# Layer 0: initialising the lanes of the per-graph neighbour sum by DMA from a zero tile, with the adjacency loads folded into the same sync-engine loop

A Trainium2 kernel in raw Bass, reviewed for correctness before it was run.

## The reference

~~~python
import numpy as np
import jax
import jax.numpy as jnp
def _softmax(x, axis=-1):
    return jax.nn.softmax(x, axis=axis)
def _gelu(x):
    return jax.nn.gelu(x, approximate=True)
def _silu(x):
    return jax.nn.silu(x)
def _sigmoid(x):
    return jax.nn.sigmoid(x)
def _layernorm(x, axis=-1, eps=1e-5):
    m = jnp.mean(x, axis=axis, keepdims=True)
    v = jnp.var(x, axis=axis, keepdims=True)
    return (x - m) / jnp.sqrt(v + eps)
def _scatter_add(tgt, idx, src, axis=0):
    return tgt.at[idx].add(src)
def _segment_sum(src, seg, n):
    return jax.ops.segment_sum(src, seg, n)
kernel_name = 'mk_adj_preln_d4_adj_64_6379af'
def setup_inputs(seed: int = 0):
    np.random.seed(seed)
    _w = jnp.asarray
    def _rec_inputs():
        import jax
        import jax.numpy as jnp
        _gk = jax.random.key(seed)
        x = -0.006082 + 1.001 * jax.random.normal(jax.random.fold_in(_gk, 1), (128, 128, 64), jnp.float32)
        _a = jax.random.bernoulli(jax.random.fold_in(_gk, 2), 0.0625, (128, 128, 128))
        _a = jnp.logical_or(_a, jnp.swapaxes(_a, -1, -2))
        _a = jnp.logical_or(_a, jnp.eye(128, dtype=bool))
        _af = _a.astype(jnp.float32)
        _af = _af * jax.random.uniform(jax.random.fold_in(_gk, 3), (128, 128, 128), jnp.float32, 0.05, 4.42607)
        adj = _af
        _nm = jnp.ones((128, 128), dtype=bool)
        nodemask = jnp.where(_nm, 1.0, 0.0).astype(jnp.float32)
        return x, adj, nodemask
    x, adj, nodemask = _rec_inputs()
    def _L0_gnn_setup():
        import jax, jax.numpy as jnp
        import numpy as np
        key = jax.random.key(seed)
        ks = jax.random.split(key, 6)
        B, N, F, H, O = (2, 512, 64, 192, 64)
        x = jax.random.normal(ks[0], (B, N, F), dtype=jnp.float32)
        adj = jax.random.normal(ks[1], (B, N, N), dtype=jnp.float32)
        W1 = jax.random.normal(ks[2], (2 * F, H), dtype=jnp.float32) * (1.0 / np.sqrt(2 * F))
        b1 = jax.random.normal(ks[3], (H,), dtype=jnp.float32) * 0.02
        W2 = jax.random.normal(ks[4], (H, O), dtype=jnp.float32) * (1.0 / np.sqrt(H))
        b2 = jax.random.normal(ks[5], (O,), dtype=jnp.float32) * 0.02
        return {'x': x, 'adj': adj, 'W1': W1, 'b1': b1, 'W2': W2, 'b2': b2}
    _L0_gnn_all = _L0_gnn_setup()
    _L0_gnn_in = {k: v for k, v in _L0_gnn_all.items() if k in ('W1', 'b1', 'W2', 'b2', )}
    del _L0_gnn_all
    def _L1_gnn_setup():
        import jax, jax.numpy as jnp
        import numpy as np
        NORM = 1.0
        def _glorot(key, shape):
            fan_in, fan_out = shape
            lim = float(np.sqrt(6.0 / (fan_in + fan_out)))
            return jax.random.uniform(key, shape, jnp.float32, -lim, lim)
        def _gcn_layer(h, adj, W, b):
            msg = h @ W + b
            agg = jnp.einsum('bij,bjd->bid', adj, msg) / NORM
            return jax.nn.relu(agg)
        key = jax.random.key(seed)
        ks = jax.random.split(key, 12)
        B, N = (8, 2048)
        latent, hidden, out_dim = (64, 128, 64)
        inp = {'latent_features': jax.random.normal(ks[0], (B, N, latent), jnp.float32), 'adjacency_matrix': jax.random.uniform(ks[1], (B, N, N), jnp.float32), 'node_mask': jnp.ones((B, N, 1), jnp.float32), 'W0': _glorot(ks[2], (latent, hidden)), 'b0': jnp.zeros((hidden,), jnp.float32), 'W1': _glorot(ks[3], (hidden, hidden)), 'b1': jnp.zeros((hidden,), jnp.float32), 'W2': _glorot(ks[4], (hidden, hidden)), 'b2': jnp.zeros((hidden,), jnp.float32), 'Wout': _glorot(ks[5], (hidden, out_dim)), 'bout': jnp.zeros((out_dim,), jnp.float32)}
        return inp
    _L1_gnn_all = _L1_gnn_setup()
    _L1_gnn_in = {k: v for k, v in _L1_gnn_all.items() if k in ('W0', 'b0', 'W1', 'b1', 'W2', 'b2', 'Wout', 'bout', )}
    del _L1_gnn_all
    def _L2_gnn_setup():
        import jax, jax.numpy as jnp
        import numpy as np
        B, N, D_IN, D_OUT = (16, 2048, 64, 64)
        BN_EPS = 1e-05
        key = jax.random.key(seed)
        k_x, k_adj, k_len, k_w = jax.random.split(key, 4)
        x = jax.random.normal(k_x, (B, N, D_IN), dtype=jnp.float32)
        adj_matrix = jax.random.uniform(k_adj, (B, N, N), dtype=jnp.float32)
        lengths = jax.random.randint(k_len, (B,), N // 2, N + 1)
        mask = (jnp.arange(N)[None, :] < lengths[:, None]).astype(jnp.float32)
        weight = jax.random.normal(k_w, (D_IN, D_OUT), dtype=jnp.float32) * np.sqrt(2.0 / (D_IN + D_OUT))
        bias = jnp.zeros((D_OUT,), dtype=jnp.float32)
        gamma = jnp.ones((D_OUT,), dtype=jnp.float32)
        beta = jnp.zeros((D_OUT,), dtype=jnp.float32)
        return {'x': x, 'adj_matrix': adj_matrix, 'mask': mask, 'weight': weight, 'bias': bias, 'gamma': gamma, 'beta': beta}
    _L2_gnn_all = _L2_gnn_setup()
    _L2_gnn_in = {k: v for k, v in _L2_gnn_all.items() if k in ('weight', 'bias', 'gamma', 'beta', )}
    del _L2_gnn_all
    def _L3_gnn_setup():
        import jax, jax.numpy as jnp
        import numpy as np
        B, N, H = (4, 512, 64)
        key = jax.random.key(seed)
        ks = jax.random.split(key, 11)
        s = 0.05
        return {'t': jnp.float32(0.5), 'h': jax.random.normal(ks[0], (B, N, H), dtype=jnp.float32), 'adjacency': jax.random.uniform(ks[1], (B, N, N), dtype=jnp.float32), 'W1': jax.random.normal(ks[2], (2 * H, H), dtype=jnp.float32) * s, 'b1': jax.random.normal(ks[3], (H,), dtype=jnp.float32) * s, 'W2': jax.random.normal(ks[4], (H, H), dtype=jnp.float32) * s, 'b2': jax.random.normal(ks[5], (H,), dtype=jnp.float32) * s, 'E1': jax.random.normal(ks[6], (2 * H, H), dtype=jnp.float32) * s, 'be1': jax.random.normal(ks[7], (H,), dtype=jnp.float32) * s, 'E2': jax.random.normal(ks[8], (H, 1), dtype=jnp.float32) * s, 'be2': jax.random.normal(ks[9], (1,), dtype=jnp.float32) * s}
    _L3_gnn_all = _L3_gnn_setup()
    _L3_gnn_in = {k: v for k, v in _L3_gnn_all.items() if k in ('t', 'W1', 'b1', 'W2', 'b2', 'E1', 'be1', 'E2', 'be2', )}
    del _L3_gnn_all
    return {
        "x": x,
        "adj": adj,
        "nodemask": nodemask,
        "L0_gnn_W1": _L0_gnn_in["W1"],
        "L0_gnn_b1": _L0_gnn_in["b1"],
        "L0_gnn_W2": _L0_gnn_in["W2"],
        "L0_gnn_b2": _L0_gnn_in["b2"],
        "L1_gnn_W0": _L1_gnn_in["W0"],
        "L1_gnn_b0": _L1_gnn_in["b0"],
        "L1_gnn_W1": _L1_gnn_in["W1"],
        "L1_gnn_b1": _L1_gnn_in["b1"],
        "L1_gnn_W2": _L1_gnn_in["W2"],
        "L1_gnn_b2": _L1_gnn_in["b2"],
        "L1_gnn_Wout": _L1_gnn_in["Wout"],
        "L1_gnn_bout": _L1_gnn_in["bout"],
        "L2_gnn_weight": _L2_gnn_in["weight"],
        "L2_gnn_bias": _L2_gnn_in["bias"],
        "L2_gnn_gamma": _L2_gnn_in["gamma"],
        "L2_gnn_beta": _L2_gnn_in["beta"],
        "L3_gnn_t": _L3_gnn_in["t"],
        "L3_gnn_W1": _L3_gnn_in["W1"],
        "L3_gnn_b1": _L3_gnn_in["b1"],
        "L3_gnn_W2": _L3_gnn_in["W2"],
        "L3_gnn_b2": _L3_gnn_in["b2"],
        "L3_gnn_E1": _L3_gnn_in["E1"],
        "L3_gnn_be1": _L3_gnn_in["be1"],
        "L3_gnn_E2": _L3_gnn_in["E2"],
        "L3_gnn_be2": _L3_gnn_in["be2"],
    }
def reference(x, adj, nodemask, L0_gnn_W1, L0_gnn_b1, L0_gnn_W2, L0_gnn_b2, L1_gnn_W0, L1_gnn_b0, L1_gnn_W1, L1_gnn_b1, L1_gnn_W2, L1_gnn_b2, L1_gnn_Wout, L1_gnn_bout, L2_gnn_weight, L2_gnn_bias, L2_gnn_gamma, L2_gnn_beta, L3_gnn_t, L3_gnn_W1, L3_gnn_b1, L3_gnn_W2, L3_gnn_b2, L3_gnn_E1, L3_gnn_be1, L3_gnn_E2, L3_gnn_be2):
    import jax
    import jax.numpy as jnp
    def _L0_gnn_ref(x, adj, W1, b1, W2, b2):
        import jax, jax.numpy as jnp
        import numpy as np
        F = x.shape[-1]
        mask = (adj > 0.0).astype(x.dtype)
        W1a, W1b = (W1[:F], W1[F:])
        xj_proj = x @ W1a
        diff = x[:, :, None, :] - x[:, None, :, :]
        h = jax.nn.relu(xj_proj[:, :, None, :] + diff @ W1b + b1)
        hm = jnp.einsum('bjkh,bjk->bjh', h, mask)
        deg = jnp.sum(mask, axis=-1)
        return hm @ W2 + deg[..., None] * b2
    def _L1_gnn_ref(latent_features, adjacency_matrix, node_mask, W0, b0, W1, b1, W2, b2, Wout, bout):
        import jax, jax.numpy as jnp
        import numpy as np
        NORM = 1.0
        def _glorot(key, shape):
            fan_in, fan_out = shape
            lim = float(np.sqrt(6.0 / (fan_in + fan_out)))
            return jax.random.uniform(key, shape, jnp.float32, -lim, lim)
        def _gcn_layer(h, adj, W, b):
            msg = h @ W + b
            agg = jnp.einsum('bij,bjd->bid', adj, msg) / NORM
            return jax.nn.relu(agg)
        h = _gcn_layer(latent_features, adjacency_matrix, W0, b0)
        h = _gcn_layer(h, adjacency_matrix, W1, b1)
        h = _gcn_layer(h, adjacency_matrix, W2, b2)
        return (h @ Wout + bout) * node_mask
    def _L2_gnn_ref(x, adj_matrix, mask, weight, bias, gamma, beta):
        import jax, jax.numpy as jnp
        import numpy as np
        B, N, D_IN, D_OUT = (16, 2048, 64, 64)
        BN_EPS = 1e-05
        y = jnp.matmul(adj_matrix, x) + x
        y = jnp.matmul(y, weight) + bias
        norm = jnp.linalg.norm(y, axis=2, keepdims=True)
        y = y / jnp.maximum(norm, 1e-12)
        m = mask[..., None]
        cnt = jnp.sum(mask)
        mean = jnp.sum(y * m, axis=(0, 1)) / cnt
        var = jnp.sum((y - mean) ** 2 * m, axis=(0, 1)) / cnt
        y = ((y - mean) / jnp.sqrt(var + BN_EPS) * gamma + beta) * m
        return jax.nn.relu(y)
    def _L3_gnn_ref(t, h, adjacency, W1, b1, W2, b2, E1, be1, E2, be2):
        import jax, jax.numpy as jnp
        import numpy as np
        B, N, H = (4, 512, 64)
        messages = jnp.einsum('bij,bjh->bih', adjacency, h)
        node_in = jnp.concatenate([h, messages], axis=-1)
        dh = jnp.tanh(node_in @ W1 + b1) @ W2 + b2
        hd = h.shape[-1]
        pi = h @ E1[:hd]
        pj = h @ E1[hd:]
        eh = jnp.tanh(pi[:, :, None, :] + pj[:, None, :, :] + be1)
        edge_updates = (eh @ E2)[..., 0] + be2[0]
        _ = adjacency + edge_updates
        return dh
    h = jnp.maximum(_layernorm(x, axis=-1), 0.0)
    x = x + _L0_gnn_ref(h, adj, L0_gnn_W1, L0_gnn_b1, L0_gnn_W2, L0_gnn_b2)
    h = jnp.maximum(_layernorm(x, axis=-1), 0.0)
    x = x + _L1_gnn_ref(h, adj, nodemask[..., None], L1_gnn_W0, L1_gnn_b0, L1_gnn_W1, L1_gnn_b1, L1_gnn_W2, L1_gnn_b2, L1_gnn_Wout, L1_gnn_bout)
    h = jnp.maximum(_layernorm(x, axis=-1), 0.0)
    x = x + _L2_gnn_ref(h, adj, nodemask, L2_gnn_weight, L2_gnn_bias, L2_gnn_gamma, L2_gnn_beta)
    h = jnp.maximum(_layernorm(x, axis=-1), 0.0)
    x = x + _L3_gnn_ref(L3_gnn_t, h, adj, L3_gnn_W1, L3_gnn_b1, L3_gnn_W2, L3_gnn_b2, L3_gnn_E1, L3_gnn_be1, L3_gnn_E2, L3_gnn_be2)
    return x
_drawn_inputs = setup_inputs
def setup_inputs(seed=0):
    import zlib
    import numpy as np
    out = dict(_drawn_inputs(seed))
    spreads = {'L1_gnn_b0': (0.0, 0.1),
     'L1_gnn_b1': (0.0, 0.755),
     'L1_gnn_b2': (0.0, 0.8),
     'L1_gnn_bout': (0.0, 0.8),
     'L2_gnn_bias': (0.0, 0.8),
     'L2_gnn_gamma': (1.0, 0.6),
     'L2_gnn_beta': (0.0, 0.8)}
    factors = {'L0_gnn_b1': 3.298,
     'L2_gnn_weight': 8.0,
     'L3_gnn_W1': 8.0,
     'L3_gnn_b1': 8.0,
     'L3_gnn_W2': 8.0,
     'L3_gnn_b2': 8.0}
    for name, (base, spread) in spreads.items():
        noise = np.random.default_rng([zlib.crc32(name.encode()), seed]).standard_normal(out[name].shape)
        drawn = base * np.exp(spread * noise) if base else spread * noise
        out[name] = jnp.asarray(drawn.astype(out[name].dtype))
    for name, factor in factors.items():
        out[name] = (out[name] * factor).astype(out[name].dtype)
    return out
~~~

## The kernel before

This version passed the check below.

Parts that the change does not touch are left out, as marked.

~~~python
import concourse.bass as bass
from concourse import mybir
from contextlib import ExitStack
F32 = mybir.dt.float32
F16 = mybir.dt.float16
I32 = mybir.dt.int32
ALU = mybir.AluOpType
ACT = mybir.ActivationFunctionType
AX = mybir.AxisListType
def gnn_stack_kernel(nc, a, out):
    B, N, F = a["x"].shape
    H = a["L0_gnn_W2"].shape[0]
    D1 = a["L1_gnn_W0"].shape[1]
    GS = 4
    NG = B // GS
    NI = NG // 2
    SU = 4
    SC = 2 * SU
    SS = 3
    SB = 2
    SW = 256
    MAXR = -(-N // SC)
    MINC = 2
    NC = MAXR - MINC
    MAXC = MAXR
    WHOLE = 1.5 * 2.0 ** 23
    EPS = 1e-5
    KEY = 257.0
    XC = 512
    NXC = B * F // XC
    GX = XC // F
    ctx = ExitStack()
    with ctx:
        def sb(name, shape, dt=F32):
            return ctx.enter_context(nc.sbuf_tensor(name, shape, dt))
        def sem(name):
            return ctx.enter_context(nc.semaphore(name))
# ... lines 38 to 89 left out
        rstd = sb("rstd", [N, B])
        nmr = sb("nmr", [N, B])
        adj_in = sb("adj_in", [N, 2, GS * N])
        sgn = sb("sgn", [N, GS * N], F16)
        mask = sb("mask", [N, 2, GS * N], F16)
        CH = SC * N
        work = sb("work", [N, 2 * (B * F + 4 * XC)], F16)
        y = work[:, 0:2 * B * F].bitcast(F32)
        tmp = work[:, 2 * B * F:].bitcast(F32).rearrange("p (a c) -> p a c", c=XC)
        places = [0]
        def place(size):
            places[0] += size
            assert places[0] <= 2 * (B * F + 4 * XC)
            return work[:, places[0] - size:places[0]]
        onehot = place(2 * CH)
        onehot2 = place(SS * N)
        rs = place(2 * GS * CH).rearrange("p (u q t j) -> p u q t j", u=2, q=GS, t=SC)
        rs2 = place(2 * GS * SS * N).rearrange("p (u q t j) -> p u q t j", u=2, q=GS, t=SS)
        hostT = place(4 * GS * N).bitcast(F32).rearrange("p (u j) -> p u j", u=2)
        rankT = place(GS * N)
        acc2 = place(4 * SS * H).bitcast(F32).rearrange("p (u c) -> p u c", u=2)
        onediff = sb("onediff", [N, 2 * CH], F16)
        host = sb("host", [N, 2, GS * N], F16)
        ranks2 = place(GS * N)
        degp = sb("degp", [N, GS])
        over = sb("over", [N, GS, NC])
        rounded = sb("rounded", [N, GS, NC])
        rows_or = sb("rows_or", [N, GS, NC], F16)
        nfull = sb("nfull", [N, GS])
        own = sb("own", [N, GS])
        left = sb("left", [N, GS])
        least = sb("least", [N, GS])
        whole = sb("whole", [N, GS])
        pieces = sb("pieces", [N, GS], F16)
        pad = sb("pad", [N, GS])
        start = sb("start", [N, GS])
        end = sb("end", [N, GS])
        shift = sb("shift", [N, GS])
        chunks = sb("chunks", [1, B], I32)
        neg_pad = sb("neg_pad", [N, 2, GS])
        h0 = sb("h0", [N, GS * F])
        hT0 = sb("hT0", [F + 1, 2, GS * N])
        ac32 = sb("ac32", [N, 4, 2 * H])
        ac_hi = sb("ac_hi", [N, 4, 2 * H], F16)
        ac_lo = sb("ac_lo", [N, 4, 2 * H], F16)
        acc = sb("acc", [N, 4, SU * H])
        hm2 = sb("hm2", [N, 2, 2 * N])
        hmTa = sb("hmTa", [N, 2, N])
        hmTb = sb("hmTb", [H - N + 1, 2, GS * N])
        SLOT = (1, 2, 4, 5)
        hn = onediff[:, 0:4 * 7 * F].bitcast(F32).rearrange("p (u f) -> p u f", u=2)
        msg = adj_in
        hid = acc[:, 0:2, 0:GS * N]
        upd = acc[:, 2:4, 0:GS * F]
        ss = sb("ss", [N, B])
        stat = acc[:, 2, GS * F:GS * F + 6 * F].rearrange("p (k f) -> p k f", f=F)
        slots = ctx.enter_context(nc.psum_tensor("slot_banks", [N, 4 * 512], F32))
        bank = [slots[:, n * 512:(n + 1) * 512] for n in range(4)]
        bank += [ctx.enter_context(nc.psum_tensor(f"bank{n}", [N, 512], F32)) for n in range(4, 8)]
# ... lines 149 to 199 left out
        ALL_W = 16 * len(loads)
        def load_adj(eng, g, p):
            eng.dma_start(adj_in[:, p, :].rearrange("i (b j) -> i b j", j=N), adj_v[:, ds(GS * g, GS), :])\
               .then_inc(s_adj[p], 16)
# ... lines 204 to 209 left out
        def layernorm_var(dve, n, cols=every):
# ... lines 211 to 216 left out
            v.scalar_tensor_tensor(out=dif[:, cols], in0=dif[:, cols], scalar=F / 4.0, in1=dif[:, cols],
                                   op0=ALU.mult, op1=ALU.mult).then_inc(s_lnstep, 1)
            dve.wait_ge(s_lnstep, 2 * n)
            v.tensor_tensor(var[:, cols], var[:, cols], dif[:, cols], ALU.add).then_inc(s_var64, 1)
        def layernorm_rstd(dve, n, cols=every):
# ... lines 222 to 225 left out
            v.scalar_tensor_tensor(out=nmr[:, cols], in0=msum[:, cols], scalar=-0.5, in1=rstd[:, cols],
                                   op0=ALU.mult, op1=ALU.mult).then_inc(s_ln, 1)
        def layernorm_scales(dve, n):
            layernorm_var(dve, n)
            layernorm_rstd(dve, n)
        def stats(b):
            return nc.vector.bn_stats(bn6[:, ds(b, 1), :].rearrange("p a t -> p (a t)"), x[:, ds(b * F, F)])
        s_adjTp = sem("adj_transposed")
        s_sg = sem("sign_made")
        s_mask = sem("mask_made")
        s_rank = sem("ranks_made")
        s_rs = sem("ranks_copied")
        s_deg = sem("degree_row_copied")
        s_dc = sem("degree_columns_made")
        s_rows = sem("rows_per_candidate_made")
        s_sum = sem("rows_per_candidate_summed")
        s_nop = sem("slot_count_step")
        s_degp = sem("degrees_copied")
        s_pieces = sem("pieces_counted")
        s_from = sem("rows_from_first_made")
        s_n = sem("slot_counts_ready")
        s_st = sem("first_host_rows_made")
        s_first = sem("first_host_rows_copied")
        s_host = sem("host_rows_ready")
        s_rkT = sem("transposed_ranks_made")
        s_rankT = sem("transposed_ranks_copied")
        s_hr = sem("host_ranks_made")
        s_hostT = sem("host_ranks_copied")
        s_rs2 = sem("host_slot_ranks_made")
        s_h = sem("h_normalised")
        s_hTp = sem("h_transposed")
        s_hT = sem("h_transpose_copied")
        s_AC = sem("AC_product_made")
        s_hi = sem("AC_high_part_made")
        s_lo = sem("AC_low_part_made")
        s_acc0 = sem("sum_initialised")
        s_G = sem("onehot_chunk_made")
        s_D = sem("onehot_difference_made")
        s_G2 = sem("shared_onehot_made")
        s_seed = sem("second_half_seeded")
        s_done = [sem(f"own_half{k}_gathered") for k in range(2)]
        s_free = [sem(f"own_half{k}_summed") for k in range(2)]
        s_done2 = sem("shared_slots_gathered")
        s_free2 = sem("shared_slots_cut")
        s_half = sem("neighbour_sums_paired")
        s_hm = sem("neighbour_sum_ready")
        s_T = sem("sum_transposed")
        s_hmT = sem("sum_transpose_copied")
        s_W2 = sem("layer0_update_made")
        s_x0 = sem("x_updated_layer0")
        s_bn0 = sem("layer1_stats_made")
        pT, pU, pSmall = bank[6][:, 0:2 * N], bank[7][:, 0:F], bank[7][:, F:F + GS * NC]
        pA3, pDeg, pH, pAC = bank[5], bank[4], bank[4], bank[6]
        def unit(pair, first, count):
            return slots[:, pair * SU * SW:(pair + 1) * SU * SW].rearrange("p (t c) -> p t c", c=SW)[:, first:first + count, 0:H]
        def known(v):
            return isinstance(v, int)
        def pe_adj(pe, g, p, use):
            pe.wait_ge(s_adj[p], use * 16 + 16)
            pe.wait_ge(s_hostT, g)
            for q in range(GS):
                last = nc.tensor.transpose(pA3[:, q * N:(q + 1) * N], adj_in[:, p, q * N:(q + 1) * N], ident[:, :])
            last.then_inc(s_adjTp, 1)
        def pe_h(pe, g):
            for q in range(GS):
# ... lines 291 to 336 left out
        def pe_transpose_sum(pe, b, g, p, q):
            pe.wait_ge(s_hm, b + 1)
            pe.wait_ge(s_hostT, g + 1)
            if not (known(b) and b + 4 > B):
# ... lines 341 to 348 left out
            for t in range(2):
                nc.tensor.matmul(pT[:, N:2 * N], acc[:, q, t * H + N:t * H + 2 * N], ident[:, :], start=(t == 0),
                                 stop=False, is_transpose=True)
            nc.tensor.matmul(pT[:, N:2 * N], hm2[:, q % 2, N:2 * N], part, start=False, stop=True).then_inc(s_T, 1)
        def pe_update(pe, b, g, p, q):
            pe.wait_ge(s_hmT, b + 1)
# ... lines 355 to 382 left out
        def pe_slots(pe, b, g, u, q, regs, first_done, halfway, between):
# ... lines 384 to 389 left out
            pe.wait_ge(s_lo, b + 1)
            pe.wait_ge(s_n, g + 1)
            n = pe.value_load(chunks[0:1, ds(b, 1)], min_val=1, max_val=NC + 1)
            at = next_chunk()
# ... lines 394 to 413 left out
            pe.wait_ge(s_G2, b + 1)
            pe_gathers(q % 2, SS, lambda t: onehot2[:, t * N:(t + 1) * N], q).then_inc(s_done2, 1)
        def around(i, body, *more):
            for u in range(2):
                g = 2 * i + u
                for q in range(GS):
                    nxt = None if known(g) and g == NG - 1 else g + 1
                    body(8 * i + 4 * u + q, g, u, q, nxt, 1 - u, i if u == 0 else i + 1)
        def all_iterations(eng, body, prefetch_back_edge=False):
            around(0, body)
            with nc.Fori(1, NI - 1, engines=bass.OrderedEngineSet([eng.engine]),
# ... lines 425 to 432 left out
        def act_adj(act, g, p):
            act.wait_ge(s_adjTp, g + 1)
            nc.scalar.activation(adjT[:, ds(g * (GS * N), GS * N)], pA3[:, :], ACT.Copy)
            nc.scalar.activation(sgn[:, :], pA3[:, :], ACT.Sign).then_inc(s_sg, 1)
            act.wait_ge(s_sg, g + 1)
            nc.scalar.activation(mask[:, p, :], sgn[:, :], ACT.Relu).then_inc(s_mask, 1)
        def act_hT(act, g, p):
            act.wait_ge(s_hTp, g + 1)
            nc.scalar.activation(hT0[0:F, p, :], pH[0:F, :], ACT.Copy).then_inc(s_hT, 1)
        def act_h(act, g):
            act.wait_ge(s_hTp, g)
            for q in range(GS):
                last = nc.scalar.activation(h0[:, q * F:(q + 1) * F], x[:, ds((g * GS + q) * F, F)], ACT.Relu,
                                            bias=nmr[:, ds(g * GS + q, 1)], scale=rstd[:, ds(g * GS + q, 1)])
            last.then_inc(s_h, 1)
        def act_rank(act, g, p, first, count):
            act.wait_ge(s_rank, g + 1)
            for t in range(first, first + count):
                last = nc.scalar.activation(rs[:, p, :, t, :], pA3[:, :].rearrange("p (q j) -> p q j", q=GS),
                                            ACT.Copy, bias=-float(t))
            if first + count == SC:
                last.then_inc(s_rs, 1)
# ... lines 455 to 463 left out
            nc.scalar.activation(ranks2, pA3[:, :], ACT.Copy)
            nc.scalar.activation(hostT[:, p, :], pH[:, :], ACT.Copy, scale=-1.0).then_inc(s_hostT, 1)
        def act_host_slots(act, g, p):
            act.wait_ge(s_hostT, g + 1)
            for t in range(SS):
                last = nc.scalar.activation(rs2[:, p, :, t, :], ranks2.rearrange("p (q j) -> p q j", q=GS),
                                            ACT.Copy, bias=-float(t))
            last.then_inc(s_rs2, 1)
        def act_degrees(act, g, p, updates):
            act.wait_ge(s_rank, g + 1)
            if updates is not None:
                act.wait_ge(s_W2, updates)
            nc.scalar.activation(hmTb[F:F + 1, p, :], pDeg[F:F + 1, :], ACT.Copy).then_inc(s_deg, 1)
        def act_ac(act, b, q):
            act.wait_ge(s_AC, b + 1)
            if not (known(b) and b < 2):
                act.wait_ge(s_acc0, b - 1)
            if not (known(b) and b < 4):
                act.wait_ge(s_lo, b - 3)
            nc.scalar.activation(ac32[:, q, :], pAC[:, 0:2 * H], ACT.Copy)
            nc.scalar.activation(ac_hi[:, q, :], pAC[:, 0:2 * H], ACT.Copy).then_inc(s_hi, 1)
        def act_pads(act, b, g, p, q):
            act.wait_ge(s_n, g + 1)
            act.wait_ge(s_hi, b + 1)
            if not (known(b) and b < 4):
                act.wait_ge(s_hm, b - 3)
            nc.scalar.activation(acc[:, q, :].rearrange("p (t h) -> p t h", t=SU),
                                 ac32[:, q, 0:H].unsqueeze(1).broadcast_to([N, SU, H]), ACT.Relu,
                                 scale=neg_pad[:, p, q:q + 1]).then_inc(s_acc0, 1)
        def act_shared(act, b, q):
            if not (known(b) and b < 2):
                act.wait_ge(s_hm, b - 1)
            act.wait_ge(s_done2, b + 1)
            nc.scalar.activation(acc2[:, q % 2, :].rearrange("p (t h) -> p t h", t=SS), unit(q % 2, 0, SS),
                                 ACT.Relu, scale=-1.0).then_inc(s_free2, 1)
        def act_seed(act, b, q):
            act.wait_ge(s_hi, b + 1)
            act.wait_ge(s_free2, b)
            nc.scalar.activation(unit((q + 1) % 2, 0, SU), ac32[:, q, 0:H].unsqueeze(1).broadcast_to([N, SU, H]),
                                 ACT.Copy).then_inc(s_seed, 1)
        def act_sum(act, b, p, q):
            act.wait_ge(s_T, b + 1)
            nc.scalar.activation(hmTa[:, q % 2, :], pT[:, 0:N], ACT.Copy, scale=unscale[:, 0:1])
            nc.scalar.activation(hmTb[0:H - N, p, q * N:(q + 1) * N], pT[0:H - N, N:2 * N], ACT.Copy,
                                 scale=unscale[0:H - N, 0:1]).then_inc(s_hmT, 1)
        def dve_rows(dve, g):
            v = nc.vector
            dve.wait_ge(s_dc, g + 1)
            v.scalar_tensor_tensor(out=over[:, :, :], in0=pSmall[:, 0:GS].unsqueeze(2).broadcast_to([N, GS, NC]),
                                   scalar=1.0 / SS, in1=cand[:, :].unsqueeze(1).broadcast_to([N, GS, NC]),
                                   op0=ALU.mult, op1=ALU.subtract).then_inc(s_nop, 1)
            v.tensor_scalar(degp[:, :], pSmall[:, 0:GS], float(SS - 1), None, ALU.add).then_inc(s_degp, 1)
            dve.wait_ge(s_nop, 9 * g + 1)
            v.tensor_scalar(rounded[:, :, :], over[:, :, :], 1.0 / SS, WHOLE, ALU.max, ALU.add).then_inc(s_nop, 1)
            dve.wait_ge(s_nop, 9 * g + 2)
            v.tensor_scalar(rows_or[:, :, :], rounded[:, :, :], WHOLE, None, ALU.subtract).then_inc(s_rows, 1)
        def dve_full(dve, g):
            v = nc.vector
            dve.wait_ge(s_sum, g + 1)
            v.tensor_scalar(over[:, :, :], pSmall.rearrange("p (q c) -> p q c", q=GS), float(N), None, ALU.is_gt)\
             .then_inc(s_nop, 1)
        def dve_count_full(dve, g):
# ... lines 526 to 528 left out
        def dve_own(dve, g):
            v = nc.vector
            dve.wait_ge(s_nop, 9 * g + 4)
            v.tensor_scalar(chunks[:, ds(g * GS, GS)], nfull[0:1, :], 1.0, None, ALU.add)
            v.tensor_scalar(own[:, :], nfull[:, :], float(SC), float(SC * MINC), ALU.mult, ALU.add).then_inc(s_nop, 1)
        def dve_left(dve, g):
            v = nc.vector
            dve.wait_ge(s_degp, g + 1)
            dve.wait_ge(s_nop, 9 * g + 5)
            v.tensor_tensor(left[:, :], degp[:, :], own[:, :], ALU.subtract).then_inc(s_nop, 1)
        def dve_pieces(dve, g):
            v = nc.vector
            dve.wait_ge(s_nop, 9 * g + 6)
            v.tensor_scalar(least[:, :], left[:, :], float(SS - 1), -1.0, ALU.max, ALU.add).then_inc(s_nop, 1)
            dve.wait_ge(s_nop, 9 * g + 7)
            v.tensor_scalar(whole[:, :], least[:, :], 1.0 / SS, WHOLE, ALU.mult, ALU.add).then_inc(s_nop, 1)
            dve.wait_ge(s_nop, 9 * g + 8)
            v.tensor_scalar(pieces[:, :], whole[:, :], WHOLE, None, ALU.subtract).then_inc(s_pieces, 1)
        def dve_pads(dve, g, p):
            v = nc.vector
            dve.wait_ge(s_pieces, g + 1)
            v.scalar_tensor_tensor(out=pad[:, :], in0=pieces[:, :], scalar=-float(SS), in1=left[:, :],
                                   op0=ALU.mult, op1=ALU.add).then_inc(s_nop, 1)
        def dve_neg_pads(dve, g, p):
            v = nc.vector
            dve.wait_ge(s_nop, 9 * g + 9)
            v.tensor_scalar(neg_pad[:, p, :], pad[:, :], -float(SS - 1), 1.0 / SU, ALU.add, ALU.mult).then_inc(s_n, 1)
        def dve_first_rows(dve, g, p):
            dve.wait_ge(s_st, g + 1)
            dve.wait_ge(s_host, g)
            nc.vector.tensor_copy(start[:, :], pSmall[:, 0:GS])
            nc.vector.tensor_tensor(end[:, :], pSmall[:, 0:GS], pieces[:, :], ALU.add)
            nc.vector.scalar_tensor_tensor(out=shift[:, :], in0=pSmall[:, 0:GS], scalar=float(SS), in1=own[:, :],
                                           op0=ALU.mult, op1=ALU.subtract).then_inc(s_first, 1)
        def dve_from_first(dve, g, p):
            dve.wait_ge(s_first, g + 1)
            for q in range(GS):
                last = nc.vector.tensor_scalar(host[:, p, q * N:(q + 1) * N], row16[:, :], start[:, q:q + 1], None,
                                               ALU.is_ge)
            last.then_inc(s_from, 1)
        def dve_host_rows(dve, g, p):
            dve.wait_ge(s_from, g + 1)
            for q in range(GS):
                rows = host[:, p, q * N:(q + 1) * N]
                last = nc.vector.scalar_tensor_tensor(out=rows, in0=row16[:, :], scalar=end[:, q:q + 1], in1=rows,
                                                      op0=ALU.is_lt, op1=ALU.mult)
            last.then_inc(s_host, 1)
        def dve_onehot(dve, ranks, key, pos):
            dve.reg_alu(pos, pos, CH, ALU.bitwise_xor)
            at = dve.snap(pos, min_val=0, max_val=CH)
            nc.vector.tensor_scalar(onehot[:, ds(at, CH)], ranks.rearrange("p t j -> p (t j)"),
# ... lines 580 to 588 left out
        def dve_half(k, q):
            sums = acc[:, q, :].rearrange("p (t h) -> p t h", t=SU)
            nc.vector.scalar_tensor_tensor(out=sums, in0=unit((q + k) % 2, 0, SU), scalar=0.0, in1=sums,
                                           op0=ALU.min, op1=ALU.add).then_inc(s_free[k], 1)
        def dve_slots(dve, b, g, u, q, regs, gap, halfway, middle, beside, summed, late):
# ... lines 594 to 611 left out
            if not (known(b) and b == B - 1):
                g1, p1, q1 = group_of(b, g, u, q, -1)
                dve.wait_ge(s_n, g1 + 1)
                dve.reg_load(count_reg, chunks[0:1, ds(b + 1, 1)])
            halfway()
# ... lines 617 to 638 left out
        def pool_low(pool, b, q):
            pool.wait_ge(s_hi, b + 1)
            nc.gpsimd.tensor_tensor(ac_lo[:, q, :], ac32[:, q, :], ac_hi[:, q, :], ALU.subtract)\
              .then_inc(s_lo, 1)
        def pool_sum(pool, b, g, q, total, first):
            pool.wait_ge(s_n, g + 1)
            n = pool.value_load(chunks[0:1, ds(b, 1)], min_val=1, max_val=NC + 1)
            pool.reg_add(total, total, n)
            pool.wait_ge(s_free2, b + 1)
            if not (known(b) and b == B - 1):
                pool.reg_add(first, total, 1)
                pool.wait_ge(s_D, first)
            else:
                pool.reg_add(first, total, B)
                pool.wait_ge(s_free[1], first)
            nc.gpsimd.tensor_tensor(acc[:, q, 0:2 * H], acc[:, q, 0:2 * H], acc[:, q, 2 * H:4 * H], ALU.add)
            shared = acc2[:, q % 2, :]
            nc.gpsimd.tensor_tensor(shared[:, 0:H], shared[:, 0:H], shared[:, H:2 * H], ALU.add).then_inc(s_half, 1)
            pool.wait_ge(s_half, b + 1)
            nc.gpsimd.tensor_tensor(hm2[:, q % 2, 0:H], shared[:, 0:H], shared[:, 2 * H:3 * H], ALU.add).then_inc(s_hm, 1)
        with nc.Block() as block:
            @block.sync
            def _(sp):
                load_adj(sp, 0, 0)
                for n in range(4):
                    sp.dma_start(x3[:, 32 * n:32 * n + 32, :], x_v[:, 32 * n:32 * n + 32, :]).then_inc(s_x[n], 16)
                load_adj(sp, 1, 1)
                for dst, src in loads:
                    sp.dma_start(dst, src).then_inc(s_w, 16)
                with sp.Fori(1, NI) as i:
                    for p in range(2):
                        sp.wait_ge(s_adjTp, 2 * i + p - 1)
                        load_adj(sp, 2 * i + p, p)
            @block.tensor
            def _(pe):
                regs = [pe.alloc_register(f"pe_{r}")
                        for r in ("own_chunk", "own_chunk_before", "onehot_place", "difference")]
                pe.reg_mov(regs[0], 0)
                pe.reg_mov(regs[2], 0)
                pe.reg_mov(regs[3], 0)
                pe.wait_ge(s_const, 1)
                pe_adj(pe, 0, 0, 0)
                pe_degrees(pe, 0, 0)
                pe_rank(pe, 0, 0)
                pe_sum_rows(pe, 0)
                pe.wait_ge(s_w0, ALL_W0)
                nc.tensor.transpose(bank[0][:, 0:N], nm_in[:, :], ident[:, :]).then_inc(s_nmT, 1)
                pe_first_rows(pe, 0)
                pe_rank_nodes(pe, 0, 0)
                pe.wait_ge(s_nm, 1)
                nc.tensor.matmul(bank[1][:, 0:B], ones[:, :], nm[:, :], start=True, stop=True).then_inc(s_cnt, 1)
                pe_host_ranks(pe, 0, 0)
                pe.wait_ge(s_h, 1)
                pe.wait_ge(s_hostT, 1)
                pe_h(pe, 0)
                pe_ac(pe, 0, 0, 0, 0)
                pe_ac(pe, 1, 0, 0, 1)
                def step(b, g, u, q, nxt, p, use):
                    def first_done():
                        if not (known(b) and b + 2 >= B):
                            pe_ac(pe, b + 2, *group_of(b, g, u, q, -2))
                    def halfway():
                        if nxt is not None:
                            if q == 0:
                                pe_adj(pe, nxt, p, use)
                            if q == 1:
                                pe.wait_ge(s_h, nxt + 1)
# ... lines 706 to 731 left out
            def _(act):
# ... lines 733 to 749 left out
                act_pads(act, 0, 0, 0, 0)
                def step(b, g, u, q, nxt, p, use):
                    if not (known(b) and b == 0):
                        act_shared(act, b - 1, (q + 3) % GS)
# ... lines 754 to 785 left out
            def _(dve):
# ... lines 787 to 856 left out
                layernorm_var(dve, 2, halves[1])
                dve.wait_ge(s_n, 1)
                dve.reg_load(regs[4], chunks[0:1, 0:1])
                def step(b, g, u, q, nxt, p, use):
                    def halfway():
                        if not (known(b) and b < 2):
# ... lines 863 to 881 left out
                    def late():
                        if nxt is not None:
                            if q == 0:
                                dve_rows(dve, nxt)
                            if q == 1:
                                dve_pieces(dve, nxt)
                            if q == 2:
                                dve_from_first(dve, nxt, p)
                        if known(b) and b == 0:
                            layernorm_rstd(dve, 2, halves[1])
                    def gap():
                        if not (known(b) and b < 3):
                            dve_updated_stats(dve, b - 2)
                    dve_slots(dve, b, g, u, q, regs, gap, halfway, middle, beside, summed, late)
                all_iterations(dve, step, prefetch_back_edge=True)
                for b in range(B - 2, B):
                    dve_update(dve, b)
                for b in range(B - 2, B):
                    dve_updated_stats(dve, b)
                dve.wait_ge(s_x0, B)
                stats(B - 1).then_inc(s_bn0, 1)
            @block.gpsimd
            def _(pool):
                g = nc.gpsimd
                g.memset(ident[:, :], 0.0)
                g.memset(ident16[:, :], 0.0)
                g.memset(before16[:, :], 1.0)
                g.memset(rankw[:, :], 1.0).then_inc(s_pstep, 1)
                pool.wait_ge(s_pstep, 1)
                for m in (ident, ident16):
                    g.affine_select(out=m[:, :], in_=m[:, :], compare_op=ALU.not_equal, fill=1.0,
                                    base=0, pattern=[[-1, N]], channel_multiplier=1)
                g.affine_select(out=before16[:, :], in_=before16[:, :], compare_op=ALU.is_gt, fill=0.0,
                                base=0, pattern=[[1, N]], channel_multiplier=-1)
                g.affine_select(out=rankw[:, :], in_=rankw[:, :], compare_op=ALU.is_ge, fill=0.0,
                                base=0, pattern=[[1, N]], channel_multiplier=-1).then_inc(s_pstep, 1)
                pool.wait_ge(s_pstep, 2)
                g.affine_select(out=rankw[:, :], in_=rankw[:, :], compare_op=ALU.not_equal, fill=KEY,
                                base=0, pattern=[[-1, N]], channel_multiplier=1)
                g.memset(ones16[:, :], 1.0)
                g.memset(hm2[:, :, H:2 * N], 0.0)
                g.memset(ones[:, :], 1.0)
                g.memset(eps_col[:, :], EPS)
                g.iota(row_i[:, :], pattern=[[1, N]], base=0, channel_multiplier=0)
                g.iota(cand_i[:, :], pattern=[[1, NC]], base=MINC, channel_multiplier=0)
                g.iota(key_i[:, :], pattern=[[SC, MAXC + 1]], base=int(KEY), channel_multiplier=0)\
                 .then_inc(s_const, 1)
                pool.wait_ge(s_wmax, 1)
                g.partition_all_reduce(wmax_all[:, :], wmax[:, :], N, bass.bass_isa.ReduceOp.max)\
# ... lines 931 to 935 left out
                pool_low(pool, 1, 1)
                def step(b, g, u, q, nxt, p, use):
                    if not (known(b) and b + 2 >= B):
                        pool_low(pool, b + 2, (q + 2) % GS)
                    pool_sum(pool, b, g, q, total, first)
                all_iterations(pool, step)
        s_hn1 = [sem(f"l1_h_normalised{u}") for u in range(2)]
        s_p1 = [sem(f"l1_stage_done{u}") for u in range(2)]
# ... lines 944 to 946 left out
        ST = 7
# ... lines 948 to 965 left out
        with nc.Block() as block:
# ... lines 967 to 1000 left out
            def _(act):
# ... lines 1002 to 1006 left out
                def group_pair(i, more):
                    for st in range(ST):
                        for u in range(2):
# ... lines 1010 to 1014 left out
                            elif st in (1, 3, 5):
                                nc.scalar.activation(hid[:, u, :], ps[:, :], ACT.Relu).then_inc(s_c1[u], 1)
                            elif more:
                                for q in {2: (0,), 4: (1,), 6: (2, 3)}[st]:
# ... lines 1019 to 1033 left out
            def _(dve):
# ... lines 1035 to 1043 left out
                def group_pair(i, before):
                    for st in (2, 4):
                        for u in range(2):
                            dve.wait_ge(s_p1[u], ST * i + st + 1)
                            bias = l1b1 if st == 2 else l1b2
                            nc.vector.tensor_tensor(
                                msg[:, u, :].rearrange("p (q d) -> p q d", q=GS),
                                l1_bank(u, st)[:, :].rearrange("p (q d) -> p q d", q=GS),
                                bias[:, :].unsqueeze(1).broadcast_to([N, GS, D1]), ALU.add).then_inc(s_c1[u], 1)
                        if before is not None:
                            if st == 2:
# ... lines 1055 to 1065 left out
                    for u in range(2):
                        dve.wait_ge(s_c1[u], ST * i + ST)
                        nc.vector.tensor_tensor(up3[u], up3[u],
                                                nm[:, ds(GS * grp(u, i), GS)].unsqueeze(2).broadcast_to([N, GS, F]),
                                                ALU.mult).then_inc(s_t1[u], 1)
                    for u in range(2):
                        xg = x[:, ds(GS * grp(u, i) * F, GS * F)]
# ... lines 1073 to 1077 left out
                for u in range(2):
                    dve.wait_ge(s_t1[u], 2 * NI)
                pair_stats(NI - 1, 0, 2 * GS).then_inc(s_bn1, 1)
        s_hn2 = [sem(f"l2_h_normalised{u}") for u in range(2)]
        s_agg2 = [sem(f"l2_neighbours_summed{u}") for u in range(2)]
# ... lines 1083 to 1099 left out
        with nc.Block() as block:
# ... lines 1101 to 1141 left out
            def _(dve):
                v = nc.vector
                dve.wait_ge(s_bn1, NI)
                layernorm_scales(dve, 4)
                def copy_sums(i, u):
                    dve.wait_ge(s_agg2[u], i + 1)
                    v.tensor_copy(msg[:, u, 0:2 * N], bank[4 * u][:, 0:2 * N]).then_inc(s_aggs2[u], 1)
                def write_y(i, u):
                    b0 = GS * grp(u, i)
                    dve.wait_ge(s_lin2[u], i + 1)
                    v.tensor_tensor(y[:, ds(b0 * F, GS * F)].rearrange("p (q f) -> p q f", q=GS),
                                    bank[4 * u + 1][:, 0:GS * F].rearrange("p (q f) -> p q f", q=GS),
                                    l2b[:, :].unsqueeze(1).broadcast_to([N, GS, F]), ALU.add).then_inc(s_y2[u], 1)
                def stats_y(i, u):
                    b0 = GS * grp(u, i)
# ... lines 1157 to 1171 left out
                pairs(dve, pair)
                stats_y(NI - 1, 1).then_inc(s_sq, 1)
                m0, q0, m1, q1 = (bn6[:, :, k] for k in (1, 2, 4, 5))
                dve.wait_ge(s_sq, 1)
# ... lines 1176 to 1181 left out
                v.scalar_tensor_tensor(out=ss[:, :], in0=dif[:, :], scalar=F / 2.0, in1=var[:, :],
                                       op0=ALU.mult, op1=ALU.add).then_inc(s_sq, 1)
        s_nrm = sem("row_norms_ready")
        s_y = [sem(f"y_chunk_normalised{k}") for k in range(2)]
# ... lines 1186 to 1200 left out
        AHEAD = 3
# ... lines 1202 to 1212 left out
        def normalise(eng, ops, k):
            with eng.Fori(0, NXC // 2) as n:
                c = 2 * n + k
                ops.tensor_tensor(g3(yc(c)), g3(yc(c)), per_graph(ss, c), ALU.mult).then_inc(s_y[k], 1)
        def centre(eng, ops, k):
            with eng.Fori(0, NXC // 2) as n:
                c = 2 * n + k
                ops.tensor_tensor(g3(yc(c)), g3(yc(c)), per_feature(stat[:, 1, :]), ALU.subtract).then_inc(s_d[k], 1)
        with nc.Block() as block:
# ... lines 1222 to 1237 left out
            def _(dve):
# ... lines 1239 to 1249 left out
                dve.wait_ge(s_cutmask, 3)
                v.tensor_tensor(blk, bank[0][0:GX, :], block_mask, ALU.mult).then_inc(s_blk, 1)
                dve.wait_ge(s_tot, 1)
                settled(v.tensor_reduce(stat[:, 0, :], bank[1][:, :].rearrange("p (g f) -> p f g", f=F), AX.X, ALU.add))
                v.tensor_scalar(stat[:, 1, :], stat[:, 0, :], rcnt[:, :], None, ALU.mult).then_inc(s_mean, 1)
                dve.wait_ge(s_mean, 1)
                centre(dve, v, 0)
                dve.wait_ge(s_dms, NXC)
                v.tensor_tensor(blk, bank[2][0:GX, :], block_mask, ALU.mult).then_inc(s_blk, 1)
                dve.wait_ge(s_tot, 2)
                settled(v.tensor_reduce(stat[:, 2, :], bank[3][:, :].rearrange("p (g f) -> p f g", f=F), AX.X, ALU.add))
# ... lines 1261 to 1264 left out
                def scale(c):
                    v.tensor_tensor(g3(yc(c)), g3(yc(c)), per_feature(stat[:, 5, :]), ALU.mult).then_inc(s_ya, 1)
                def chunk_stats(c):
                    dve.wait_ge(s_xn[c % 2], c // 2 + 1)
# ... lines 1269 to 1335 left out
        with nc.Block() as block:
# ... lines 1337 to 1395 left out
            def _(dve):
# ... lines 1397 to 1400 left out
                def update(i, u):
                    if not (known(i) and i == 0):
                        dve.wait_ge(s_out[u], 16 * i)
                    v.tensor_tensor(upd[:, u, :].rearrange("p (q f) -> p q f", q=GS),
                                    x[:, ds(GS * grp(u, i) * F, GS * F)].rearrange("p (q f) -> p q f", q=GS),
                                    l3b2[:, :].unsqueeze(1).broadcast_to([N, GS, F]), ALU.add).then_inc(s_xb[u], 1)
                    dve.wait_ge(s_dh[u], i + 1)
                    dve.wait_ge(s_xb[u], i + 1)
# ... lines 1409 to 1420 left out
            @block.sync
            def _(sp):
                with sp.Fori(0, NI) as i:
                    for u in range(2):
                        sp.wait_ge(s_new[u], i + 1)
                        sp.dma_start(out_v[:, ds(GS * grp(u, i), GS), :],
                                     upd[:, u, :].rearrange("p (q f) -> p q f", q=GS)).then_inc(s_out[u], 16)
                for u in range(2):
                    sp.wait_ge(s_out[u], 16 * NI)
_INS = ["x", "adj", "nodemask", "L0_gnn_W1", "L0_gnn_b1", "L0_gnn_W2", "L0_gnn_b2",
        "L1_gnn_W0", "L1_gnn_b0", "L1_gnn_W1", "L1_gnn_b1", "L1_gnn_W2", "L1_gnn_b2",
        "L1_gnn_Wout", "L1_gnn_bout", "L2_gnn_weight", "L2_gnn_bias", "L2_gnn_gamma",
        "L2_gnn_beta", "L3_gnn_W1", "L3_gnn_b1", "L3_gnn_W2", "L3_gnn_b2"]
_OUTS = [((128, 128, 64), "float32")]
def kernel(**inputs):
# ... lines 1436 to 1441 left out
    for name in _INS:
        v = _np.ascontiguousarray(inputs[name])
        arrays[f"in_{name}_dram"] = v
        args[name] = nc.dram_tensor(f"in_{name}_dram", v.shape, _mybir.dt.from_np(v.dtype), kind="ExternalInput").ap()
    outs = [nc.dram_tensor(f"out_{i}_dram", s, _mybir.dt.from_np(_np.dtype(d)), kind="ExternalOutput").ap()
# ... lines 1447 to 1451 left out
~~~

## The change

The change takes work off ScalarE in the layer-0 loop. Of the four lanes in each sum buffer `acc[:, q]`, only lane 0 now receives the padding correction; the other three are filled by an SBUF-to-SBUF DMA from a small zero tile. The sync engine issues these clears up to three graphs ahead, as soon as the graph that last used the slot has been transposed, and issues the adjacency prefetch from the same loop. Since one lane now carries the whole correction, `neg_pad` drops its factor `1.0 / SU`.

~~~diff
--- before.py
+++ after.py
@@ -110,8 +110,9 @@
         acc2 = place(4 * SS * H).bitcast(F32).rearrange("p (u c) -> p u c", u=2)
         onediff = sb("onediff", [N, 2 * CH], F16)
         host = sb("host", [N, 2, GS * N], F16)
         ranks2 = place(GS * N)
+        zeros = place(2 * H).bitcast(F32)
         degp = sb("degp", [N, GS])
         over = sb("over", [N, GS, NC])
         rounded = sb("rounded", [N, GS, NC])
         rows_or = sb("rows_or", [N, GS, NC], F16)
@@ -258,8 +259,10 @@
         s_AC = sem("AC_product_made")
         s_hi = sem("AC_high_part_made")
         s_lo = sem("AC_low_part_made")
         s_acc0 = sem("sum_initialised")
+        s_zeros = sem("zeros_made")
+        s_clear = sem("sum_lanes_cleared")
         s_G = sem("onehot_chunk_made")
         s_D = sem("onehot_difference_made")
         s_G2 = sem("shared_onehot_made")
         s_seed = sem("second_half_seeded")
@@ -484,12 +487,10 @@
             nc.scalar.activation(ac_hi[:, q, :], pAC[:, 0:2 * H], ACT.Copy).then_inc(s_hi, 1)
         def act_pads(act, b, g, p, q):
             act.wait_ge(s_n, g + 1)
             act.wait_ge(s_hi, b + 1)
-            if not (known(b) and b < 4):
-                act.wait_ge(s_hm, b - 3)
-            nc.scalar.activation(acc[:, q, :].rearrange("p (t h) -> p t h", t=SU),
-                                 ac32[:, q, 0:H].unsqueeze(1).broadcast_to([N, SU, H]), ACT.Relu,
+            act.wait_ge(s_clear, 16 * b + 16)
+            nc.scalar.activation(acc[:, q, 0:H], ac32[:, q, 0:H], ACT.Relu,
                                  scale=neg_pad[:, p, q:q + 1]).then_inc(s_acc0, 1)
         def act_shared(act, b, q):
             if not (known(b) and b < 2):
                 act.wait_ge(s_hm, b - 1)
@@ -551,9 +552,9 @@
                                    op0=ALU.mult, op1=ALU.add).then_inc(s_nop, 1)
         def dve_neg_pads(dve, g, p):
             v = nc.vector
             dve.wait_ge(s_nop, 9 * g + 9)
-            v.tensor_scalar(neg_pad[:, p, :], pad[:, :], -float(SS - 1), 1.0 / SU, ALU.add, ALU.mult).then_inc(s_n, 1)
+            v.tensor_scalar(neg_pad[:, p, :], pad[:, :], -float(SS - 1), None, ALU.add).then_inc(s_n, 1)
         def dve_first_rows(dve, g, p):
             dve.wait_ge(s_st, g + 1)
             dve.wait_ge(s_host, g)
             nc.vector.tensor_copy(start[:, :], pSmall[:, 0:GS])
@@ -664,12 +665,24 @@
                     sp.dma_start(x3[:, 32 * n:32 * n + 32, :], x_v[:, 32 * n:32 * n + 32, :]).then_inc(s_x[n], 16)
                 load_adj(sp, 1, 1)
                 for dst, src in loads:
                     sp.dma_start(dst, src).then_inc(s_w, 16)
-                with sp.Fori(1, NI) as i:
-                    for p in range(2):
-                        sp.wait_ge(s_adjTp, 2 * i + p - 1)
-                        load_adj(sp, 2 * i + p, p)
+                def clear_lanes(q):
+                    sp.dma_start(acc[:, q, H:SU * H].rearrange("p (t h) -> p t h", t=SU - 1),
+                                 zeros.unsqueeze(1).broadcast_to([N, SU - 1, H])).then_inc(s_clear, 16)
+                def step(b, g, u, q, nxt, p, use):
+                    if q == 0 and not (known(g) and g + 2 >= NG):
+                        sp.wait_ge(s_adjTp, g + 1)
+                        load_adj(sp, g + 2, u)
+                    if not (known(b) and b + 4 > B):
+                        if not (known(b) and b < 1):
+                            sp.wait_ge(s_T, b)
+                        clear_lanes((q + 3) % GS)
+                sp.wait_ge(s_zeros, 1)
+                for q in range(GS - 1):
+                    clear_lanes(q)
+                all_iterations(sp, step)
+                sp.wait_ge(s_clear, 16 * B)
             @block.tensor
             def _(pe):
                 regs = [pe.alloc_register(f"pe_{r}")
                         for r in ("own_chunk", "own_chunk_before", "onehot_place", "difference")]
@@ -902,8 +915,9 @@
                 stats(B - 1).then_inc(s_bn0, 1)
             @block.gpsimd
             def _(pool):
                 g = nc.gpsimd
+                g.memset(zeros, 0.0).then_inc(s_zeros, 1)
                 g.memset(ident[:, :], 0.0)
                 g.memset(ident16[:, :], 0.0)
                 g.memset(before16[:, :], 1.0)
                 g.memset(rankw[:, :], 1.0).then_inc(s_pstep, 1)
~~~

## The check

The check is the build for the chip, then a run in the instruction-level simulator with its race detector on. The run must end, and the outputs must be finite and agree with the reference within bounds. The ways it can end:

A. it passes
B. a data race: two accesses to the same memory (SBUF, PSUM or DRAM) that nothing orders, a PSUM bank conflict among them
C. a semaphore race: a wait that different increments can meet, or an increment or clear that is not ordered with a wait and can change what the wait sees
D. deadlock or hang: instructions wait on each other for ever, whether the build finds the cycle, the simulator stops, or the run times out
E. NaN or inf turns up in an output or on the way
F. wrong values: finite, but they differ from the reference by more than the check allows
G. a read of memory that was never written or still holds another tile's data, or an access out of bounds
H. the build refuses the kernel: no space, an operand or instruction that the hardware rules do not allow, or a check of the builder such as low-precision accumulation
I. the chip stops the program with an error

## The review, before the run

**Space and shapes.** The `place` total was 19072 fp16 elements. `zeros` adds 384, giving 19456 of 20480, so the assert holds and the fp32 view is [128, 192]. The area overlaps `tmp`, but `acc2` and `ranks2` already do, and those views appear to belong to later layers. The clear's two sides are both [128, 3, 192]. The source repeats through a zero step and the destination names each element once. Safe.

**Zero tile.** Pool writes it with `g.memset(zeros, 0.0).then_inc(s_zeros, 1)`, and SP waits `s_zeros` before the first clear. Safe.

**Numerics.** Four lanes of relu(ac·n/4) summed to relu(ac·n). Lane 0 now holds that value and three lanes hold zero. `dve_neg_pads` drops the 1/4 to match. Safe.

**Adjacency prefetch.** The old loop waited `2 * i + p - 1` and loaded group `2 * i + p`. The new one waits `g + 1` and loads `g + 2` into `u`, with the same pairing. Groups 30 and 31 skip. Safe.

**Counts.** There are 3 prologue clears plus one per step for b = 0 to 124, which makes 128. The last wait in `act_pads` is 16·127+16 = 2048, equal to the final `16 * B`. No wait is unreachable.

**Deadlock.** The clear for graph b needs `s_T` ≥ b-3, which is the transpose of graph b-4. That depends on earlier pads only. `s_adjTp` ≥ g+1 is produced a group earlier. No cycle found.

**Reuse of `acc[:, q]`.** Its last readers are the PE transposes, which wait for Pool's `s_hm`. The last PE matmul increments `s_T`, and SP waits `s_T` ≥ b before clearing slot (b+3)%4, which graph b-1 used. The removed `s_hm` wait is covered through `s_T` and then `s_clear`, provided the `s_clear` wait really names its own DMA.

**`s_clear`, the least trusted place.** All 128 clears increment one semaphore, and ACT takes partial counts from it with `act.wait_ge(s_clear, 16 * b + 16)`.

The prologue issues three clears with no wait between them. Step 0 adds a fourth after only `s_adjTp` ≥ 1, which does not depend on any clear. Four DMAs, worth 64 increments, can therefore be in flight when ACT waits for 16. Those 16 may be a mixture from clears 0, 1, 2 and 3.

The Trainium skill, in "DMA: Bandwidth & Descriptors", says that a DMA's engines post their increments separately, that completion is not FIFO per issuing engine, and that each in-flight slot needs its own semaphore. Issuing every clear from SP therefore does not repair the wait.

Steady state is no better. SP issues clear b+3 once `s_T` ≥ b. That proves graph b passed its own pad wait, for which 16·b+16 increments were required. Clears b, b+1 and b+2 may all be outstanding while ACT waits for 16·b+16.

The consequence is real. ACT raises `s_acc0` too early, and DVE's read-modify-write of all four lanes in `dve_half` can then meet a clear still landing.

The rest of the file avoids this pattern. The four x loads use `s_x[n]`, the adjacency loads use `s_adj[p]`, and the stores use `s_out[u]`. Where many loads share `s_w`, the visible target `ALL_W` is the sum over all of them. Here only the final SP wait, `16 * B`, and ACT's last wait are full-sum waits. Four semaphores indexed by slot would close this, because a slot's next clear follows use of its previous one.

The detector should object to the wait itself. If it tracks only the data, the report would be DVE against the clear DMA. If it treats one queue as ordered, the kernel passes.

Chances: A 0.19, B 0.10, C 0.64, D 0.02, E 0.01, F 0.01, G 0.01, H 0.02, I 0.00.

Forecast: C

## The result

The version failed with a semaphore race.

~~~text
SemaphoreRace: Activation (I-5245) waits for semaphore $152 sum_lanes_cleared >= 16, which can be met by SP (I-82) (incremented it to 16) and also by SP (I-87) (incremented it to 64): on hardware the wait may pass after either.
~~~

## The repair

A later version passed the same check. Against the failing version:

~~~diff
--- before.py
+++ after.py
@@ -255,19 +255,19 @@
         s_rs2 = sem("host_slot_ranks_made")
         s_h = sem("h_normalised")
         s_hTp = sem("h_transposed")
         s_hT = sem("h_transpose_copied")
         s_AC = sem("AC_product_made")
         s_hi = sem("AC_high_part_made")
         s_lo = sem("AC_low_part_made")
         s_acc0 = sem("sum_initialised")
         s_zeros = sem("zeros_made")
-        s_clear = sem("sum_lanes_cleared")
+        s_clear = [sem(f"sum_lanes_cleared{q}") for q in range(GS)]
         s_G = sem("onehot_chunk_made")
         s_D = sem("onehot_difference_made")
         s_G2 = sem("shared_onehot_made")
         s_seed = sem("second_half_seeded")
         s_done = [sem(f"own_half{k}_gathered") for k in range(2)]
         s_free = [sem(f"own_half{k}_summed") for k in range(2)]
         s_done2 = sem("shared_slots_gathered")
         s_free2 = sem("shared_slots_cut")
         s_half = sem("neighbour_sums_paired")
@@ -482,19 +482,19 @@
             if not (known(b) and b < 2):
                 act.wait_ge(s_acc0, b - 1)
             if not (known(b) and b < 4):
                 act.wait_ge(s_lo, b - 3)
             nc.scalar.activation(ac32[:, q, :], pAC[:, 0:2 * H], ACT.Copy)
             nc.scalar.activation(ac_hi[:, q, :], pAC[:, 0:2 * H], ACT.Copy).then_inc(s_hi, 1)
         def act_pads(act, b, g, p, q):
             act.wait_ge(s_n, g + 1)
             act.wait_ge(s_hi, b + 1)
-            act.wait_ge(s_clear, 16 * b + 16)
+            act.wait_ge(s_clear[q], 16 * g + 16)
             nc.scalar.activation(acc[:, q, 0:H], ac32[:, q, 0:H], ACT.Relu,
                                  scale=neg_pad[:, p, q:q + 1]).then_inc(s_acc0, 1)
         def act_shared(act, b, q):
             if not (known(b) and b < 2):
                 act.wait_ge(s_hm, b - 1)
             act.wait_ge(s_done2, b + 1)
             nc.scalar.activation(acc2[:, q % 2, :].rearrange("p (t h) -> p t h", t=SS), unit(q % 2, 0, SS),
                                  ACT.Relu, scale=-1.0).then_inc(s_free2, 1)
         def act_seed(act, b, q):
@@ -662,32 +662,33 @@
             def _(sp):
                 load_adj(sp, 0, 0)
                 for n in range(4):
                     sp.dma_start(x3[:, 32 * n:32 * n + 32, :], x_v[:, 32 * n:32 * n + 32, :]).then_inc(s_x[n], 16)
                 load_adj(sp, 1, 1)
                 for dst, src in loads:
                     sp.dma_start(dst, src).then_inc(s_w, 16)
                 def clear_lanes(q):
                     sp.dma_start(acc[:, q, H:SU * H].rearrange("p (t h) -> p t h", t=SU - 1),
-                                 zeros.unsqueeze(1).broadcast_to([N, SU - 1, H])).then_inc(s_clear, 16)
+                                 zeros.unsqueeze(1).broadcast_to([N, SU - 1, H])).then_inc(s_clear[q], 16)
                 def step(b, g, u, q, nxt, p, use):
                     if q == 0 and not (known(g) and g + 2 >= NG):
                         sp.wait_ge(s_adjTp, g + 1)
                         load_adj(sp, g + 2, u)
                     if not (known(b) and b + 4 > B):
                         if not (known(b) and b < 1):
                             sp.wait_ge(s_T, b)
                         clear_lanes((q + 3) % GS)
                 sp.wait_ge(s_zeros, 1)
                 for q in range(GS - 1):
                     clear_lanes(q)
                 all_iterations(sp, step)
-                sp.wait_ge(s_clear, 16 * B)
+                for q in range(GS):
+                    sp.wait_ge(s_clear[q], 16 * NG)
             @block.tensor
             def _(pe):
                 regs = [pe.alloc_register(f"pe_{r}")
                         for r in ("own_chunk", "own_chunk_before", "onehot_place", "difference")]
                 pe.reg_mov(regs[0], 0)
                 pe.reg_mov(regs[2], 0)
                 pe.reg_mov(regs[3], 0)
                 pe.wait_ge(s_const, 1)
                 pe_adj(pe, 0, 0, 0)
~~~

## Why

**The fault.** Every clear increments the same semaphore, through `.then_inc(s_clear, 16)` in `clear_lanes`. ACT takes one clear's completion from the running total with `act.wait_ge(s_clear, 16 * b + 16)`. The total says how many increments have arrived, not whose they are.

**The message, counted out.** The target 16 occurs only at b = 0, in `act_pads(act, 0, 0, 0, 0)`. On SP the order is:

1. `sp.wait_ge(s_zeros, 1)`
2. Clears of slots 0, 1 and 2, which in issue order bring the total to 16, 32 and 48.
3. Step 0: `sp.wait_ge(s_adjTp, g + 1)`, the adjacency load, then `clear_lanes((q + 3) % GS)`. The branch on `s_T` is skipped because b < 1. This fourth clear brings the total to 64.

So the increment to 16 (I-82) is the first clear, the only one ACT needs for b = 0. The increment to 64 (I-87) is the fourth, which fills slot 3 for graph 3. Nothing between them waits for an earlier clear: `s_adjTp` is raised by the PE transposes. All four DMAs can be in flight together, and 16 increments from any mixture of them satisfy ACT. That is the report: the wait "can be met by" either.

The same happens in steady state. SP issues the clear for graph b+3 once `s_T` ≥ b, which accounts for the clears of graphs 0 to b only. Clears b to b+2 may be outstanding while ACT waits for 16·b+16.

**The repair.** Three edits form the cure:

- `s_clear = [sem(f"sum_lanes_cleared{q}") for q in range(GS)]` makes one semaphore per slot.
- `.then_inc(s_clear[q], 16)` credits each clear to its own slot.
- `act.wait_ge(s_clear[q], 16 * g + 16)` waits on that slot. Since b = 4g + q, graph b is the (g+1)-th user of slot q.

A slot's next clear is issued only after `s_T` shows that its previous graph has been transposed. That graph's sum had to pass its pad step, and hence its own wait. At most one clear per semaphore is therefore in flight, and a target of 16·g+16 needs all 16 increments of that clear. This removes the ambiguity itself and does not merely quiet the check.

The closing loop over `sp.wait_ge(s_clear[q], 16 * NG)` follows from the split: 32 clears per slot give 512, and four slots give the old 2048. The old `16 * B` was a wait for the full sum and was not the ambiguous one.

**Not involved.** The zero tile and `s_zeros`, the adjacency loads in the SP loop, the lane-0 write in `act_pads` and the new `neg_pad` scale are the same in the version that passed.

**Not settled.** The message names the fourth clear rather than the second or third; no output says why. Part of the chain from `s_acc0` to `s_T` lies in omitted lines, so here it rests on the repaired version passing.

## On a chip

It can do harm. The Trainium skill page "DMA: Bandwidth & Descriptors" says that a threshold on a semaphore shared by DMAs in flight can be passed before the earlier one has landed, and it reports stale data observed on trn2 from this pattern. By the code, DVE could then add into lanes 1 to 3 of `acc[:, q]` while the clear is still writing them; clears are issued up to three graphs ahead, so how often this would happen is not shown (not run on a chip).

## The review in hindsight

The review named the semaphore, the wait and the letter. The deciding step was counting the clears that can be outstanding when ACT waits, rather than only checking that totals match: "Four DMAs, worth 64 increments, can therefore be in flight when ACT waits for 16." The 16 and the 64 are the two values in the tool's message.

It also noticed that `s_adjTp` ≥ 1 says nothing about any clear, which is why the fourth clear joins the first three. It set the new wait against the file's own habit of a semaphore per buffer in flight (`s_x[n]`, `s_adj[p]`, `s_out[u]`).

Its count check, 128 clears and a last target of 2048, was correct and would have passed the kernel had it stopped there. Its proposed cure, four semaphores indexed by slot, is the repair that passed.

## What to carry to other kernels

When a change issues DMAs ahead of their consumer, count how many increments can be outstanding on a semaphore at each wait. A target is ambiguous if a DMA not counted in it can post increments before every DMA counted in it has landed. Matching totals do not show this, and neither does issuing all the DMAs from one engine. Give each buffer slot its own semaphore, and check that the slot's next DMA is issued only after the wait for its previous one has been passed.
